# A change to a kernel

A Trainium2 kernel in raw Bass. Each change is traced through the code before it is run; then its result is given, and at the end why.

## The inputs

From the reference program:

~~~python
kernel_name = 'mk_decoder_postln_d1_seqx_r8_9a57c4'
~~~

The reference program's inputs, by name, type and shape:

~~~text
x: float32 [2, 256, 512]
ctx_4096: float32 [2, 512, 512]
L0_attn_ln_w: float32 [512]
L0_attn_ln_b: float32 [512]
L0_attn_Wq: float32 [512, 512]
L0_attn_Wk: float32 [128, 512]
L0_attn_Wv: float32 [128, 512]
L0_attn_Wo: float32 [512, 512]
L0_xattn_x1_scale: float32 [1]
L0_xattn_x1_zp: float32 [1]
L0_xattn_x2_scale: float32 [1]
L0_xattn_x2_zp: float32 [1]
L0_ffn_gate_qweight: int32 [64, 1376]
L0_ffn_gate_scales: float32 [4, 1376]
L0_ffn_gate_qzeros: int32 [4, 172]
L0_ffn_gate_g_idx: int32 [512]
L0_ffn_up_qweight: int32 [64, 1376]
L0_ffn_up_scales: float32 [4, 1376]
L0_ffn_up_qzeros: int32 [4, 172]
L0_ffn_up_g_idx: int32 [512]
L0_ffn_down_qweight: int32 [172, 512]
L0_ffn_down_scales: float32 [10, 512]
L0_ffn_down_qzeros: int32 [10, 64]
L0_ffn_down_g_idx: int32 [1376]
~~~

## The kernel

This version passes the check below. Parts that the changes do not touch are left out, as marked.

~~~python
from contextlib import ExitStack
import concourse.bass as bass
from concourse import mybir
F32, BF16, FP16, I32 = mybir.dt.float32, mybir.dt.bfloat16, mybir.dt.float16, mybir.dt.int32
ALU, ACT, AX = mybir.AluOpType, mybir.ActivationFunctionType, mybir.AxisListType
P = 128
B, S, D = 2, 256, 512
TILES = B * S // P
TPB = S // P
DC = D // P
HEADS, KV, DH = 32, 8, 16
REP = HEADS // KV
QB_BLOCKS, K_BLOCKS = HEADS // 2, KV // 2
QK = (HEADS + KV) * DH
CST_TRIG, CST_CODE, CST_SEL, CST_END = P, P + 2 * S, 4 * P + 2 * S, 4 * P + 2 * S + 2
WQ, WK, WV = 0, HEADS * DH, (HEADS + KV) * DH
WALL = (HEADS + 2 * KV) * DH
SET = 8
SETS = HEADS // SET
PAIRS = SET // 2
INTER = 1376
FC = -(-INTER // P)
GU, GD = D // P, INTER // P
MAGIC = 12582912.0
QB = 127.0
LN_EPS = 1e-5
ACT_MIN = 1e-5
PIECES = [(0, 512), (512, 512), (1024, INTER - 1024)]
def fwidth(j):
    return min(P, INTER - j * P)
def down_rows(j):
    if j < 8:
        return j, 8
    if j < 10:
        return 1024 + (j - 8), 2
    return 1280, 1
def gather_units():
    return [("gu", (m, c, p)) for p in range(len(PIECES)) for m in (1, 0) for c in range(DC)] + \
           [("down", j) for j in range(FC)]
def post_steps(b):
    return [(k, b) for k in ("attn_max", "attn_round", "attn_T", "attn_proj", "attn_ln", "ln_round", "ln_T",
                             "ctx_mm", "ctx_ln", "x2_T")]
SLOTS = B * SETS * PAIRS
MAX_LEAD = 8
SPLIT_END_AT = 4
CTX_REST_AT = 12
GU_SLOTS = 16
POST_FIRST, POST_END = 2, 8
DOWN_FIRST = 4
FFN_FIRST, FFN_EARLY = 8, 8
FILL = (1, 1, 0, 2, 1, 1, 1, 1, 1, 2)
DOWN_EARLY = 1
DOWN_CUTS = [(0, 4), (4, 8), (8, FC)]
def spread(steps, first, last):
    return [(first + n * (last - first) // len(steps), step) for n, step in enumerate(steps)]
def make_plan():
    ctx = [("ctx_op", (b, part, k)) for b in range(B) for part in range(2) for k in range(4)]
    plan = [("const", 0), ("wsum", 0), ("ln1_stats", 0), ("ln1", 0), ("trig", 0), ("xqT", 0), ("xqT", 1), ("indices", 0), ("wscale", 0),
            ("weights", 0), ("ln1_stats", 1), ("qkv", 0), ("v", 0), ("qkv", 1), ("v", 1), ("wosum", 0), ("ln1", 1),
            ("dup", 0), ("dup", 1), ("qkT", 0), ("qkT", 1), ("xqT", 2), ("xqT", 3), ("qkv", 2), ("v", 2), ("qkv", 3), ("v", 3),
            ("wo", 0)] + [("onehots", n) for n in range(3)] + ctx[:4] + [("dup", 2), ("dup", 3), ("qkT", 2), ("qkT", 3)] + ctx[4:8] + \
           [("scale_power", n) for n in range(3)] + [("split", 0), ("ints", 0)]
    ctx = ctx[8:]
    maxima = [("max", (s, q, pair)) for s in range(B * SETS) for q in range(TPB) for pair in range(PAIRS)]
    def max_steps(first, last):
        out = []
        for kind, (s, q, pair) in maxima[first:last]:
            out.append((kind, (s, q, pair)))
            if (q, pair) == (0, 0) and s >= 1:
                out.append(("maxT", s - 1))
            if pair == PAIRS - 1:
                out.append(("max_end", (s, q)))
        if first < len(maxima) <= last:
            out.append(("maxT", B * SETS - 1))
        return out
    extra = {z: [] for z in range(SLOTS + 1)}
    gather = gather_units()
    gu, down = gather[:6 * 4], gather[6 * 4:]
    half = SLOTS // B
    for z, step in spread(gu, 0, GU_SLOTS) + spread(post_steps(0), half + POST_FIRST, half + POST_END) + \
            spread(down, max(GU_SLOTS, half + DOWN_FIRST), SLOTS):
        extra[z].append(step)
    ffn = [("ffn", (0, j)) for j in range(FC)]
    for z, step in spread(ffn[:FFN_EARLY], half + FFN_FIRST, SLOTS):
        extra[z].append(step)
    ffn = ffn[FFN_EARLY:]
    lead = max_steps(0, 2 * MAX_LEAD)
    for n, step in enumerate(lead):
        plan += [step]
        if n == SPLIT_END_AT:
            plan += [("split_end", 0)]
        elif n == CTX_REST_AT:
            plan += ctx
    for z in range(SLOTS):
        ms = max_steps(2 * (z + MAX_LEAD), 2 * (z + MAX_LEAD) + 2)
        st, e, values = [("st", (z // 2, z % 2))], [x for x in extra[z] if x[0] != "ffn"], []
        if z % 2 == 0 and z >= 2:
            values += [("pv", z // 2 - 1)]
        if z % PAIRS == 1 and z > PAIRS:
            values += [("norm", z // PAIRS - 1)]
        inner = [x for x in extra[z] if x[0] == "ffn"]
        if inner:
            plan += inner + values + st + e[:1] + ms + e[1:]
        else:
            plan += ms[:1] + st + e[:1] + ms[1:] + values + e[1:]
        if z in (8, 9):
            plan += [("ctx_sum", z - 8)]
    plan += [("pv", SLOTS // 2 - 1), ("norm", B * SETS - 1)]
    post = post_steps(1)
    fill = ffn[:]
    for u in range(TPB):
        fill += [("down_mm", (0, u, c)) for c in range(3)] + [("down_out", (0, u))]
    for n, step in enumerate(post):
        plan += [step] + fill[:FILL[n]]
        fill = fill[FILL[n]:]
# ... lines 116 to 122 left out
    out, late = [], []
    for step in plan:
        if step[0] in ("gu", "down"):
            out += late + [("pre", step)]
            late = [step]
        elif step[0] in ("max", "norm", "attn_max", "attn_proj", "ctx_mm"):
            out += [step] + late
            late = []
        elif step[0] in ("st", "ffn", "down_mm"):
# ... lines 132 to 136 left out
def decoder_layer(nc, x, ctx, wT, woT, ln_w, ln_b, qscal, gidx, sc_all, zq_all, qg, qu, qd, cst, shifts, out):
    plan = make_plan()
    with ExitStack() as stack:
        def sb(name, shape, dt):
            return stack.enter_context(nc.sbuf_tensor(name, shape, dt))
        def sem(name):
            return stack.enter_context(nc.semaphore(name))
        state = sb("state", [P, TILES, D], F32)
        gb = sb("gb", [P, 2, D], F32)
        attn = gb
        tmp = sb("tmp", [P, TPB, 2, D], F32)
        region_a = sb("region_a", [P, FC * 2 * S], F32)
        w_raw = region_a[:, 0:DC * WALL].rearrange("p (c n) -> p c n", c=DC)
        wo_raw = region_a[:, DC * WALL:DC * (WALL + D)].rearrange("p (c n) -> p c n", c=DC)
        s_f32 = region_a[:, 0:INTER]
# ... lines 152 to 166 left out
        turn = down_rest[:, :, :].rearrange("p a n -> p (a n)")
        rot = [turn[:, n * QK:(n + 1) * QK] for n in range(2)]
        turned = [turn[:, (2 + n) * QK:(3 + n) * QK] for n in range(2)]
# ... lines 170 to 180 left out
        onehotT = w_up_flat[:, 3 * INTER - 19 * P // 2:3 * INTER].bitcast(BF16).rearrange("p (k r) -> p k r", k=19)
        ctx_raw = w_gu[:, 0, 0:3, :].rearrange("p c n -> p (c n)")[:, 0:B * DC * D].rearrange(
            "p (b c n) -> p b c n", b=B, c=DC)
        packed = [w_gu[:, m, DC - 1, :].bitcast(I32) for m in range(2)]
        packed_down = sb("packed_down", [P, 3, D], I32)
        nibbles = sb("nibbles", [P, 2, 512], I32)
        nib16 = sb("nib16", [P, 2, 512], BF16)
        s_rows = sb("s_rows", [P, INTER], BF16)
        z_rows = sb("z_rows", [P, INTER], BF16)
        trig = sb("trig", [P, TPB, 2 * DH], F32)
# ... lines 191 to 194 left out
        ident = sb("ident", [P, P], F32)
# ... lines 196 to 199 left out
        gixf = sb("gixf", [P, 3, 19], F32)
        shift = sb("shift", [P, DC + FC], I32)
        maxT = sb("maxT", [P, 4, S], FP16)
        small = sb("small", [P, 64], F32)
        stats = sb("stats", [P, TILES, 8], F32)
        mv = sb("mv", [P, TILES, 4], F32)
        rstd = sb("rstd", [P, TILES], F32)
        amax = sb("amax", [P, TPB, 4], F32)
        row_s = sb("row_s", [P, TILES, 4], F32)
# ... lines 209 to 214 left out
        rowcode = probs_flat[:, 2 * D:2 * D + 3 * P].rearrange("p (m r) -> p m r", m=3)
# ... lines 216 to 220 left out
        def w_halves(m, c, piece):
            n0, nn = PIECES[piece]
            both = w_gu[:, m, c, n0:n0 + nn].bitcast(FP16)
            return both[:, 0:nn], both[:, nn:2 * nn]
        def tmp16(u):
            return tmp[:, u, 0, 0:D // 2].bitcast(BF16)
        magic = small[:, 0:1]
        half_neg = small[:, 1:2]
        top, mid, unmagic = small[:, 2:3], small[:, 3:4], small[:, 36:37]
        row_sum = small[:, 37:41]
        inv_n = small[:, 4:8]
        wsum = small[:, 8:12]
        wmean = small[:, 12:16]
        wscale = small[:, 16:20]
# ... lines 235 to 244 left out
        st_bank = stack.enter_context(nc.psum_tensor("st_bank", [P, 4, 512], F32))
        dve_bank = [stack.enter_context(nc.psum_tensor(f"dve_bank{i}", [P, 512], F32)) for i in range(2)]
        pv_bank = stack.enter_context(nc.psum_tensor("pv_bank", [P, 512], F32))
        act_bank = stack.enter_context(nc.psum_tensor("act_bank", [P, 512], F32))
        in_x, in_w, in_wo = [sem(f"in_x{b}") for b in range(B)], sem("in_w"), sem("in_wo")
        in_gb, in_cst, in_s = sem("in_gb"), sem("in_cst"), sem("in_s")
        in_ctx, in_q, in_sc = [sem(f"in_ctx{b}") for b in range(B)], sem("in_q"), sem("in_sc")
        in_qd, in_trig = sem("in_qd"), sem("in_trig")
# ... lines 253 to 256 left out
        abank_full, abank_done = sem("abank_full"), sem("abank_done")
        wsum_ready, wscale_ready, w_scaled = sem("wsum_ready"), sem("wscale_ready"), sem("w_scaled")
        w_ready = sem("w_ready")
        const_ready = sem("const_ready")
        var_ready, rstd_ready = sem("var_ready"), sem("rstd_ready")
        norm_ready, scaled_ready = sem("norm_ready"), sem("scaled_ready")
        vscale_ready, fold_ready, gain_ready = sem("vscale_ready"), sem("fold_ready"), sem("gain_ready")
        rowq_ready = sem("rowq_ready")
# ... lines 265 to 267 left out
        wosum_ready, woscale_ready, wo_scaled, wo_ready = (sem(f"wo_{n}") for n in ("sum", "scale", "scaled", "ready"))
        ctx_step, ctx_ready = sem("ctx_step"), sem("ctx_ready")
# ... lines 270 to 275 left out
        onehotT_ready, srows_ready = sem("onehotT_ready"), sem("srows_ready")
# ... lines 277 to 286 left out
        units = gather_units()
        st_items, n = {}, 0
        for kind, i in plan:
# ... lines 290 to 293 left out
        for kind, i in plan:
# ... lines 295 to 301 left out
        def wait_taken(eng, item):
            eng.wait_ge(pair_free[item % 2], item // 2 + 1)
        def wait_exp(eng, n, part):
            wait_taken(eng, st_items["st", (n, part)])
        block = stack.enter_context(nc.Block())
        taken = {}
        n = 0
        for kind, i in plan:
# ... lines 310 to 313 left out
        def unit_size(unit):
            kind, i = unit
            return (P, PIECES[i[2]][1]) if kind == "gu" else (fwidth(i), D)
        class Ring:
            def __init__(self, slots):
                self.n, self.slots = 0, slots
            def fill(self, eng, free):
                if self.n >= self.slots:
                    eng.wait_ge(free, self.n - self.slots + 1)
                self.n += 1
                return (self.n - 1) % self.slots
            def take(self, eng, full):
                self.n += 1
                eng.wait_ge(full, self.n)
                return (self.n - 1) % self.slots
        class Pairs:
            def __init__(self):
                self.n = 0
            def fill(self, pe):
                if self.n >= 2:
                    pe.wait_ge(pair_free[self.n % 2], self.n // 2)
                self.n += 1
                return (self.n - 1) % 2
            def take(self, eng=None):
                self.n += 1
                if eng is not None:
                    eng.wait_ge(pair_full, self.n)
                return (self.n - 1) % 2
        @block.sync
        def _(sp):
            xt = x.rearrange("b (u p) d -> p (b u) d", p=P)
            sp.dma_start(state[:, 0:TPB, :], xt[:, 0:TPB, :]).then_inc(in_x[0], 16)
            sp.dma_start(gb[:, 0, :], ln_w.partition_broadcast(P)).then_inc(in_gb, 16)
            sp.dma_start(gb[:, 1, :], ln_b.partition_broadcast(P)).then_inc(in_gb, 16)
            sp.dma_start(ident[:, :], cst[:, 0:P]).then_inc(in_cst, 16)
            sp.dma_start(w_raw, wT).then_inc(in_w, 16)
            sp.dma_start(state[:, TPB:, :], xt[:, TPB:, :]).then_inc(in_x[1], 16)
            sp.dma_start(wo_raw, woT).then_inc(in_wo, 16)
            sp.dma_start(trig_rows, cst[0:DH, CST_TRIG:CST_CODE]).then_inc(in_trig, 16)
            sp.dma_start(scal[:, :], qscal).then_inc(in_s, 16)
            sp.dma_start(shift[:, :], shifts).then_inc(in_s, 16)
            sp.dma_start(gix[:, :], gidx).then_inc(in_s, 16)
            sp.dma_start(is_gu, cst[:, CST_SEL:CST_END]).then_inc(in_s, 16)
            sp.dma_start(zq[96:P, :], zq_all).then_inc(in_sc, 16)
            sp.dma_start(rowcode[:, :, :], cst[:, CST_CODE:CST_SEL]).then_inc(in_s, 16)
            for kind, i in plan:
                if kind == "weights":
                    for b in range(B):
                        sp.dma_start(ctx_raw[:, b, :, :], ctx[:, b, :, :]).then_inc(in_ctx[b], 16)
                if kind == "wo":
                    sp.wait_ge(wo_ready, 1)
                    sp.dma_start(s_f32[0:96, :], sc_all).then_inc(in_sc, 16)
                    sp.dma_start(packed[0], qg).then_inc(in_q, 16)
                    sp.dma_start(packed[1], qu).then_inc(in_q, 16)
                    sp.dma_start(packed_down[:, :, :], qd).then_inc(in_qd, 16)
                if kind == "down_out":
                    b, u = i
                    t = TPB * b + u
                    sp.wait_ge(out_ready, t + 1)
                    sp.dma_start(out.rearrange("b (u p) d -> p (b u) d", p=P)[:, t, :],
                                 state[:, t, :]).then_inc(stored, 16)
            sp.wait_ge(stored, 16 * TILES)
        @block.tensor
        def _(pe):
            ring, aring, pairs = Ring(2), Ring(1), Pairs()
            rows_done = [0]
            def transpose_rows(k, t=None):
                if t is None:
                    rows_done[0] += 1
                    pe.wait_ge(rowq_ready, rows_done[0])
                else:
                    pe.wait_ge(x1_cast, t + 1)
                aring.fill(pe, abank_done)
                dst = act_bank[:, 0:D // 2].bitcast(BF16)
                src = tmp16(k)
                for c in range(DC):
                    last = pe.transpose(dst[:, c * P:(c + 1) * P], src[:, c * P:(c + 1) * P], ident16[:, :])
                last.then_inc(abank_full, 1)
            for kind, i in plan:
                if kind == "wscale":
                    pe.wait_ge(wsum_ready, 3)
                    k = ring.fill(pe, bank_free)
                    pe.matmul(dve_bank[k][:, 0:3], ones[:, :], wsum[:, 0:3], start=True, stop=True).then_inc(bank_full, 1)
                if kind == "wo":
                    pe.wait_ge(wosum_ready, 1)
                    k = ring.fill(pe, bank_free)
                    pe.matmul(dve_bank[k][:, 0:1], ones[:, :], wsum[:, 3:4], start=True, stop=True).then_inc(bank_full, 1)
                if kind == "trig":
                    pe.wait_ge(in_cst, 16)
# ... lines 403 to 409 left out
                if kind == "xqT":
                    if i == 0:
                        pe.wait_ge(const_ready, 1)
                    transpose_rows(i % TPB)
                if kind == "qkv":
                    t = i
                    pe.wait_ge(w_ready, 1)
                    pe.wait_ge(abank_done, taken["xqT", t, t])
                    a = pairs.fill(pe)
                    for kc in range(DC):
# ... lines 420 to 534 left out
                if kind == "pv":
# ... lines 536 to 538 left out
                    if n == 0:
                        pe.wait_ge(abank_done, taken["v", TILES - 1, TILES - 1])
# ... lines 541 to 560 left out
                if kind == "attn_T":
                    for u in range(TPB):
                        transpose_rows(u)
                if kind == "attn_proj":
                    for u in range(TPB):
                        t = TPB * i + u
                        pe.wait_ge(wo_ready, 1)
                        pe.wait_ge(abank_done, taken["attn_T", i, u])
                        k = ring.fill(pe, bank_free)
                        for kc in range(DC):
# ... lines 571 to 573 left out
                if kind == "ln_T":
                    for u in range(TPB):
                        transpose_rows(u, TPB * i + u)
                if kind == "ctx_mm":
                    for u in range(TPB):
                        t = TPB * i + u
                        pe.wait_ge(abank_done, taken["ln_T", i, u])
                        k = ring.fill(pe, bank_free)
                        for kc in range(DC):
# ... lines 583 to 635 left out
        def _(act):
            aring, pairs = Ring(1), Pairs()
            rows_scaled = [0]
            def scale_rows(src):
                for u in range(TPB):
                    rows_scaled[0] += 1
                    act.wait_ge(norm_ready, rows_scaled[0])
                    act.activation(tmp[:, u, 1, :], src(u), ACT.Copy, scale=amax[:, u, 2:3]).then_inc(scaled_ready, 1)
            def evacuate_rows(t):
                aring.take(act, abank_full)
                act.activation(rowT[:, :, t * P:(t + 1) * P],
                               act_bank[:, 0:D // 2].bitcast(BF16).rearrange("p (c t) -> p c t", c=DC),
                               ACT.Copy).then_inc(abank_done, 1)
            def cast(n):
                kk, nn = unit_size(units[n])
                act.wait_ge(unpacked, n + 1)
                if n >= 2:
                    wait_taken(act, st_items[units[n - 2]])
                act.activation(nib16[0:kk, n % 2, 0:nn], nibbles[0:kk, n % 2, 0:nn], ACT.Copy).then_inc(nib_ready, 1)
            for kind, i in plan:
# ... lines 656 to 691 left out
                if kind == "v":
# ... lines 693 to 695 left out
                    act.activation(v_rows[:, i, :, 0:DH], act_bank[:, 0:P].rearrange("p (g d) -> p g d", g=KV),
                                   ACT.Copy, scale=row_s[:, i, 1:2]).then_inc(abank_done, 1)
                if kind == "ctx_op":
                    b, part, k = i
                    raw, quantised = (m[:, b, 2 * part:2 * part + 2, :] for m in (ctx_raw, ctx_q))
                    if k == 0:
                        act.wait_ge(in_ctx[b], 16)
                        act.wait_ge(const_ready, 2)
                    else:
                        act.wait_ge(ctx_step, 3 * (2 * b + part) + k)
                    if k == 0:
                        act.activation(raw, raw, ACT.Relu, scale=inv_s[:, 1:2], bias=scal[:, 3:4]).then_inc(ctx_step, 1)
                    if k == 1:
                        act.activation(raw, raw, ACT.Identity, bias=magic).then_inc(ctx_step, 1)
                    if k == 2:
                        act.activation(raw, raw, ACT.Relu, scale=-1.0, bias=top).then_inc(ctx_step, 1)
                    if k == 3:
                        act.activation(quantised, raw, ACT.Identity, scale=-1.0, bias=mid).then_inc(ctx_ready, 1)
                if kind == "onehots":
                    n0, n1 = 8 * i, min(19, 8 * i + 8)
                    aring.take(act, abank_full)
                    act.activation(onehot[:, n0:n1, :],
                                   act_bank[:, :].bitcast(BF16).rearrange("p (k r) -> p k r", r=P)[:, 0:n1 - n0, :],
                                   ACT.Copy).then_inc(abank_done, 1)
                if kind == "split":
                    act.wait_ge(in_sc, 32)
# ... lines 722 to 799 left out
        def _(pool):
            n = 0
            steps = [0]
            def done(ins):
                steps[0] += 1
                ins.then_inc(pool_step, 1)
                pool.wait_ge(pool_step, steps[0])
# ... lines 807 to 811 left out
            pool.wait_ge(const_ready, 1)
            for kind, i in plan:
# ... lines 814 to 829 left out
                if kind == "indices":
# ... lines 831 to 839 left out
                    for m, (c0, c1) in enumerate(((0, DC), (DC, 2 * DC), (2 * DC, 19))):
                        done(pool.tensor_tensor(onehotT[:, c0:c1, :], rowcode[:, m, :].unsqueeze(1).to_broadcast([P, c1 - c0, P]),
                                                f[:, 0, c0:c1].unsqueeze(2).to_broadcast([P, c1 - c0, P]), ALU.subtract))
                    done(pool.tensor_scalar(onehotT, onehotT, 0.0, None, ALU.is_equal))
                    pool.sem_inc(onehotT_ready, 1)
                    done(pool.memset(s_rows[96:P, :].bitcast(F32), 0.0))
                    done(pool.memset(z_rows[0:96, :].bitcast(F32), 0.0))
                if kind == "split":
                    pool.wait_ge(s_split, 2)
                    pool.tensor_tensor(s_rest[0:96, :], s_f32[0:96, :], s_part[0:96, :], ALU.subtract).then_inc(s_rest_ready, 1)
                    pool.wait_ge(s_rest_ready, 1)
                if kind == "ints":
# ... lines 852 to 864 left out
        def _(dve):
            ring = Ring(2)
            steps, lns, scaled = [0], [0], [0]
            def link(*instructions):
                for ins in instructions:
                    steps[0] += 1
                    ins.then_inc(dve_step, 1)
                dve.wait_ge(dve_step, steps[0])
            def statistics(tiles):
                link(*[dve.bn_stats(stats[:, t, 0:6], state[:, t, :]) for t in tiles])
                link(*[dve.bn_aggr(mv[:, t, 0:2], stats[:, t, 0:6]) for t in tiles])
                for t in tiles:
                    dve.tensor_scalar(mv[:, t, 2:3], mv[:, t, 1:2], LN_EPS, None, ALU.add).then_inc(var_ready, 1)
                lns[0] += len(tiles)
            def normalise(tiles):
                dve.wait_ge(rstd_ready, lns[0])
                link(*[dve.tensor_scalar(state[:, t, :], state[:, t, :], mv[:, t, 0:1], rstd[:, t:t + 1],
                                         ALU.subtract, ALU.mult) for t in tiles])
# ... lines 883 to 896 left out
            def row_scales(tiles):
                dve.wait_ge(abank_done, taken["trig", 0, 0])
                link(*[dve.tensor_tensor(row_s[:, t, 1:2], row_s[:, t, 0:1], wmean[:, 2:3], ALU.mult) for t in tiles],
                     *[dve.tensor_scalar(trig_s[:, t, :], trig[:, t % TPB, :], row_s[:, t, 0:1], qk_gain, ALU.mult, ALU.mult)
                       for t in tiles])
                dve.sem_inc(vscale_ready, 1)
            def quantise_rows(tiles, src):
                link(*[dve.tensor_reduce(amax[:, u, 0:1], src(u), AX.X, ALU.max, apply_absolute_value=True) for u in range(TPB)])
                link(*[dve.tensor_scalar(row_s[:, t, 0:1], amax[:, u, 0:1], ACT_MIN, 1.0 / QB, ALU.max, ALU.mult)
                       for u, t in enumerate(tiles)])
            for kind, i in plan:
                if kind == "const":
# ... lines 909 to 913 left out
                    dve.wait_ge(in_cst, 16)
# ... lines 915 to 919 left out
                    dve.sem_inc(const_ready, 1)
                if kind == "wscale":
                    k = ring.take(dve, bank_full)
                    link(dve.tensor_tensor(wmean[:, 0:3], dve_bank[k][:, 0:3], inv_n[:, 0:3], ALU.mult))
                    dve.tensor_scalar(wmean[:, 0:3], wmean[:, 0:3], 1e-5, None, ALU.max).then_inc(bank_free, 1)
                    dve.wait_ge(bank_free, ring.n)
                    dve.reciprocal(wscale[:, 0:3], wmean[:, 0:3]).then_inc(wscale_ready, 1)
                    dve.scalar_tensor_tensor(out=qk_fold, in0=wmean[:, 0:1], scalar=float(DH) ** -0.5, in1=wmean[:, 1:2],
                                             op0=ALU.mult, op1=ALU.mult).then_inc(fold_ready, 1)
                    dve.wait_ge(in_s, 80)
# ... lines 930 to 934 left out
                    dve.scalar_tensor_tensor(out=ss_off12, in0=ss_off1, scalar=float(D), in1=off2,
                                             op0=ALU.mult, op1=ALU.mult).then_inc(const_ready, 1)
                    dve.wait_ge(gain_ready, 1)
                    row_scales(range(TPB))
                if kind == "weights":
                    for n, (a, e) in enumerate(((WQ, WK), (WK, WV), (WV, WALL))):
                        dve.wait_ge(w_scaled, n + 1)
                        link(dve.tensor_scalar(w_q[:, :, a:e], w_raw[:, :, a:e], MAGIC, MAGIC, ALU.add, ALU.subtract))
                        last = dve.tensor_scalar(w_q[:, :, a:e], w_q[:, :, a:e], 1.0, -1.0, ALU.min, ALU.max)
                    last.then_inc(w_ready, 1)
                    dve.tensor_tensor(sel[:, :, :], ones[:, :].unsqueeze(1).to_broadcast([P, REP, P]),
                                      is_max.unsqueeze(2).to_broadcast([P, REP, P]), ALU.mult).then_inc(sel_ready, 1)
                if kind == "wo":
                    k = ring.take(dve, bank_full)
                    link(dve.tensor_tensor(wmean[:, 3:4], dve_bank[k][:, 0:1], inv_n[:, 3:4], ALU.mult))
                    dve.tensor_scalar(wmean[:, 3:4], wmean[:, 3:4], 1e-5, None, ALU.max).then_inc(bank_free, 1)
                    dve.wait_ge(bank_free, ring.n)
                    dve.reciprocal(wscale[:, 3:4], wmean[:, 3:4]).then_inc(woscale_ready, 1)
# ... lines 953 to 958 left out
                if kind == "ln1":
# ... lines 960 to 962 left out
                    if b >= 1:
                        dve.wait_ge(abank_done, taken["xqT", TPB * b - 1, TPB * b - 1])
                    link(*[dve.scalar_tensor_tensor(out=tmp[:, u, 1, :], in0=state[:, t, :], scalar=mv[:, t, 0:1],
                                                    in1=gb[:, 0, :], op0=ALU.subtract, op1=ALU.mult)
                           for u, t in enumerate(tiles)])
                    dve.wait_ge(rstd_ready, lns[0])
                    link(*[dve.scalar_tensor_tensor(out=tmp[:, u, 0, :], in0=tmp[:, u, 1, :], scalar=rstd[:, t:t + 1],
                                                    in1=gb[:, 1, :], op0=ALU.mult, op1=ALU.add) for u, t in enumerate(tiles)])
                    quantise_rows(tiles, lambda u: tmp[:, u, 0, :])
                    for u, t in enumerate(tiles):
                        link(dve.reciprocal(amax[:, u, 2:3], row_s[:, t, 0:1]))
                    link(*[dve.tensor_scalar(tmp[:, u, 1, :], tmp[:, u, 0, :], amax[:, u, 2:3], None, ALU.mult) for u in range(TPB)])
                    for u in range(TPB):
                        dve.tensor_scalar(tmp16(u), tmp[:, u, 1, :], MAGIC, MAGIC, ALU.add, ALU.subtract).then_inc(rowq_ready, 1)
# ... lines 977 to 1184 left out
def kernel(**inputs):
# ... lines 1186 to 1189 left out
    def pack(m):
        return np.ascontiguousarray(m.reshape(-1, P, m.shape[1]).transpose(1, 0, 2))
    part = np.arange(P)
# ... lines 1193 to 1226 left out
    qd = a["L0_ffn_down_qweight"]
    qd = np.ascontiguousarray(qd.reshape(INTER // 8, D // 8, 8).transpose(0, 2, 1)).reshape(INTER // 8, D)
# ... lines 1229 to 1247 left out
    args = [nc.dram_tensor(n, v.shape, mybir.dt.from_np(v.dtype), kind="ExternalInput").ap() for n, v in arrays.items()]
    out = nc.dram_tensor("out", (B, S, D), F32, kind="ExternalOutput").ap()
# ... lines 1250 to 1253 left out
~~~

## The check

Each version is built for the chip and then run in the instruction-level simulator with its race detector on. The run must end, and the outputs must be finite and agree with the reference within bounds. A version can fail by a data race, a semaphore race, a deadlock, NaN or inf, wrong values, a read of memory that it has not written, or a refusal by the build. The simulator fills memory that was never written with NaN and refuses most reads of bytes that still belong to an earlier tile. The race detector takes semaphore waits and drains, with what follows from them, as order. Queue order serves between TensorE's matmuls and transposes, except in the row-tile case below; on another engine it does not order a compute instruction's write after an earlier compute instruction's read, whatever the distance. It also counts as data races, when nothing orders them, two engines on one PSUM bank and 32-partition quadrant, reads included; two matmuls from different row tiles of one tiling mode into one bank and quadrant; and two Pool instructions in which different Q7 cores both read or both write the same 16 partitions, the cores being counted from each operand's start partition. A wait on an engine's compute instruction covers its earlier compute instructions. Most reads of SBUF or PSUM bytes last written under another tensor's name are refused, padding included.

## Change 1, to the kernel above

~~~diff
--- before.py
+++ after.py
@@ -40,77 +40,75 @@
 def post_steps(b):
     return [(k, b) for k in ("attn_max", "attn_round", "attn_T", "attn_proj", "attn_ln", "ln_round", "ln_T",
                              "ctx_mm", "ctx_ln", "x2_T")]
-SLOTS = B * SETS * PAIRS
+SLOTS = SETS * PAIRS
 MAX_LEAD = 8
-SPLIT_END_AT = 4
-CTX_REST_AT = 12
-GU_SLOTS = 16
-POST_FIRST, POST_END = 2, 8
-DOWN_FIRST = 4
-FFN_FIRST, FFN_EARLY = 8, 8
-FILL = (1, 1, 0, 2, 1, 1, 1, 1, 1, 2)
+GU_EARLY = 14
+FILL = (1, 1, 1, 1, 1, 1, 1, 1, 1, 2)
 DOWN_EARLY = 1
 DOWN_CUTS = [(0, 4), (4, 8), (8, FC)]
 def spread(steps, first, last):
     return [(first + n * (last - first) // len(steps), step) for n, step in enumerate(steps)]
-def make_plan():
-    ctx = [("ctx_op", (b, part, k)) for b in range(B) for part in range(2) for k in range(4)]
-    plan = [("const", 0), ("wsum", 0), ("ln1_stats", 0), ("ln1", 0), ("trig", 0), ("xqT", 0), ("xqT", 1), ("indices", 0), ("wscale", 0),
-            ("weights", 0), ("ln1_stats", 1), ("qkv", 0), ("v", 0), ("qkv", 1), ("v", 1), ("wosum", 0), ("ln1", 1),
-            ("dup", 0), ("dup", 1), ("qkT", 0), ("qkT", 1), ("xqT", 2), ("xqT", 3), ("qkv", 2), ("v", 2), ("qkv", 3), ("v", 3),
-            ("wo", 0)] + [("onehots", n) for n in range(3)] + ctx[:4] + [("dup", 2), ("dup", 3), ("qkT", 2), ("qkT", 3)] + ctx[4:8] + \
-           [("scale_power", n) for n in range(3)] + [("split", 0), ("ints", 0)]
-    ctx = ctx[8:]
-    maxima = [("max", (s, q, pair)) for s in range(B * SETS) for q in range(TPB) for pair in range(PAIRS)]
+def attention(b, lead_extra, slot_extra):
+    maxima = [("max", (s, q, pair)) for s in range(SETS * b, SETS * (b + 1)) for q in range(TPB) for pair in range(PAIRS)]
     def max_steps(first, last):
         out = []
         for kind, (s, q, pair) in maxima[first:last]:
             out.append((kind, (s, q, pair)))
-            if (q, pair) == (0, 0) and s >= 1:
+            if (q, pair) == (0, 0) and s > SETS * b:
                 out.append(("maxT", s - 1))
             if pair == PAIRS - 1:
                 out.append(("max_end", (s, q)))
         if first < len(maxima) <= last:
-            out.append(("maxT", B * SETS - 1))
+            out.append(("maxT", SETS * (b + 1) - 1))
         return out
-    extra = {z: [] for z in range(SLOTS + 1)}
-    gather = gather_units()
-    gu, down = gather[:6 * 4], gather[6 * 4:]
-    half = SLOTS // B
-    for z, step in spread(gu, 0, GU_SLOTS) + spread(post_steps(0), half + POST_FIRST, half + POST_END) + \
-            spread(down, max(GU_SLOTS, half + DOWN_FIRST), SLOTS):
-        extra[z].append(step)
-    ffn = [("ffn", (0, j)) for j in range(FC)]
-    for z, step in spread(ffn[:FFN_EARLY], half + FFN_FIRST, SLOTS):
-        extra[z].append(step)
-    ffn = ffn[FFN_EARLY:]
-    lead = max_steps(0, 2 * MAX_LEAD)
-    for n, step in enumerate(lead):
-        plan += [step]
-        if n == SPLIT_END_AT:
-            plan += [("split_end", 0)]
-        elif n == CTX_REST_AT:
-            plan += ctx
+    plan = []
+    for n in range(2 * MAX_LEAD):
+        plan += max_steps(n, n + 1) + lead_extra.get(n, [])
+    n0 = b * SLOTS // 2
     for z in range(SLOTS):
         ms = max_steps(2 * (z + MAX_LEAD), 2 * (z + MAX_LEAD) + 2)
-        st, e, values = [("st", (z // 2, z % 2))], [x for x in extra[z] if x[0] != "ffn"], []
+        st, e = [("st", (n0 + z // 2, z % 2))], slot_extra.get(z, [])
+        values = []
         if z % 2 == 0 and z >= 2:
-            values += [("pv", z // 2 - 1)]
+            values += [("pv", n0 + z // 2 - 1)]
         if z % PAIRS == 1 and z > PAIRS:
-            values += [("norm", z // PAIRS - 1)]
-        inner = [x for x in extra[z] if x[0] == "ffn"]
-        if inner:
-            plan += inner + values + st + e[:1] + ms + e[1:]
-        else:
-            plan += ms[:1] + st + e[:1] + ms[1:] + values + e[1:]
-        if z in (8, 9):
-            plan += [("ctx_sum", z - 8)]
-    plan += [("pv", SLOTS // 2 - 1), ("norm", B * SETS - 1)]
-    post = post_steps(1)
-    fill = ffn[:]
+            values += [("norm", SETS * b + z // PAIRS - 1)]
+        plan += ms[:1] + st + e[:1] + ms[1:] + values + e[1:]
+    return plan + [("pv", n0 + SLOTS // 2 - 1), ("norm", SETS * (b + 1) - 1)]
+def gather_slots(steps, first, last):
+    out = {}
+    for z, step in spread(steps, first, last):
+        out.setdefault(z, []).append(step)
+    return out
+def make_plan():
+    relu, clip, cast = ([("ctx_op", (b, part, k)) for b in range(B) for part in range(2)] for k in range(3))
+    units = gather_units()
+    gu, down = units[:2 * DC * len(PIECES)], units[2 * DC * len(PIECES):]
+    plan = [("const", 0), ("wsum", 0), ("ln1_stats", 0), ("ident", 0), ("ln1", 0), ("wscale", 0), ("ln1_round", 0), ("trig", 0),
+            ("xqT", 0), ("xqT", 1), ("weights", 0), ("ln1_stats", 1), ("indices", 0), ("wosum", 0), ("onehotT", 0), ("ctx_consts", 0),
+            ("qkv", 0), ("v", 0), ("qkv", 1), ("v", 1)] + relu[:2] + [("dup", 0), ("dup", 1), ("qkT", 0), ("qkT", 1)]
+    lead = {0: clip[:2], 1: [("onehots", n) for n in range(3)], 2: cast[:2], 3: [("wo", 0)], 4: relu[2:],
+            5: [("scale_power", 0)], 6: [("scale_power", 1)], 7: [("scale_power", 2), ("split", 0)], 8: [("ints", 0)],
+            9: clip[2:], 12: [("split_end", 0)], 15: cast[2:]}
+    early = gather_slots(gu[:GU_EARLY], 0, SLOTS)
+    early[4].append(("ctx_sum", 0))
+    early[6].append(("ctx_sum", 1))
+    plan += attention(0, lead, early)
+    late = [gu[n:n + 1] for n in range(GU_EARLY, len(gu))]
+    second = {"attn_max": late[0], "attn_round": [("ln1", 1)], "attn_T": late[1], "attn_proj": late[2], "attn_ln": [],
+              "ln_round": [("ln1_round", 1), ("xqT", 2), ("xqT", 3)], "ln_T": late[3] + late[4],
+              "ctx_mm": [("qkv", 2), ("v", 2), ("qkv", 3), ("v", 3)], "ctx_ln": [("dup", 2), ("dup", 3)],
+              "x2_T": [("qkT", 2), ("qkT", 3)]}
+    for step in post_steps(0):
+        plan += [step] + second[step[0]]
+    ffn = [("ffn", (0, j)) for j in range(FC)]
+    lead = gather_slots(ffn[:4] + late[5] + late[6] + late[7], 0, 2 * MAX_LEAD)
+    slots = gather_slots(late[8] + late[9] + down[:1] + ffn[4:6] + down[1:4] + ffn[6:8] + down[4:7] + ffn[8:9] + down[7:], 0, SLOTS)
+    plan += attention(1, lead, slots)
+    fill = ffn[9:]
     for u in range(TPB):
         fill += [("down_mm", (0, u, c)) for c in range(3)] + [("down_out", (0, u))]
-    for n, step in enumerate(post):
+    for n, step in enumerate(post_steps(1)):
         plan += [step] + fill[:FILL[n]]
         fill = fill[FILL[n]:]
     plan += fill
@@ -143,8 +141,8 @@
             return stack.enter_context(nc.semaphore(name))
         state = sb("state", [P, TILES, D], F32)
         gb = sb("gb", [P, 2, D], F32)
-        attn = gb
         tmp = sb("tmp", [P, TPB, 2, D], F32)
+        attn = tmp[:, :, 1, :]
         region_a = sb("region_a", [P, FC * 2 * S], F32)
         w_raw = region_a[:, 0:DC * WALL].rearrange("p (c n) -> p c n", c=DC)
         wo_raw = region_a[:, DC * WALL:DC * (WALL + D)].rearrange("p (c n) -> p c n", c=DC)
@@ -166,6 +164,7 @@
         w_down += [down_rest[:, j, :] for j in range(FC - DOWN_EARLY)]
         turn = down_rest[:, :, :].rearrange("p a n -> p (a n)")
         rot = [turn[:, n * QK:(n + 1) * QK] for n in range(2)]
+        ln1_tmp = [tmp, turn[:, 0:2 * TPB * D].rearrange("p (u a d) -> p u a d", u=TPB, a=2)]
         turned = [turn[:, (2 + n) * QK:(3 + n) * QK] for n in range(2)]
         halves = [turn[:, (4 + 2 * n) * QK:(6 + 2 * n) * QK].bitcast(FP16).rearrange("p (k a d) -> p k a d", a=4, d=DH)
                   for n in range(2)]
@@ -205,6 +204,7 @@
         mv = sb("mv", [P, TILES, 4], F32)
         rstd = sb("rstd", [P, TILES], F32)
         amax = sb("amax", [P, TPB, 4], F32)
+        amax1 = sb("amax1", [P, TPB, 4], F32)
         row_s = sb("row_s", [P, TILES, 4], F32)
         mrow = sb("mrow", [P, TPB, SET], F32)
         mhalf = sb("mhalf", [P, TPB, P], FP16)
@@ -224,6 +224,8 @@
             return both[:, 0:nn], both[:, nn:2 * nn]
         def tmp16(u):
             return tmp[:, u, 0, 0:D // 2].bitcast(BF16)
+        def ln1_16(b, u):
+            return ln1_tmp[b][:, u, 0, 0:D // 2].bitcast(BF16)
         magic = small[:, 0:1]
         half_neg = small[:, 1:2]
         top, mid, unmagic = small[:, 2:3], small[:, 3:4], small[:, 36:37]
@@ -266,14 +268,15 @@
         q_stacked, qk_stacked = sem("q_stacked"), sem("qk_stacked")
         v_cleared, m_cleared, sel_ready = sem("v_cleared"), sem("m_cleared"), sem("sel_ready")
         wosum_ready, woscale_ready, wo_scaled, wo_ready = (sem(f"wo_{n}") for n in ("sum", "scale", "scaled", "ready"))
-        ctx_step, ctx_ready = sem("ctx_step"), sem("ctx_ready")
+        ctx_step, ctx_clipped, ctx_ready = sem("ctx_step"), sem("ctx_clipped"), sem("ctx_ready")
+        ident_ready, ctx_const_ready = sem("ident_ready"), sem("ctx_const_ready")
         m_ready = sem("m_ready")
         probs_used = sem("probs_used")
         oT_ready, attn_ready = sem("oT_ready"), sem("attn_ready")
         high_w, low_w = sem("high_w"), sem("low_w")
         smax_ready, power_ready, x2_halved, x2_split = sem("smax_ready"), sem("power_ready"), sem("x2_halved"), sem("x2_split")
         s_powered = sem("s_powered")
-        onehotT_ready, srows_ready = sem("onehotT_ready"), sem("srows_ready")
+        index_ready, onehotT_ready, srows_ready = sem("index_ready"), sem("onehotT_ready"), sem("srows_ready")
         x1_ready, x1_scaled, x1_rounded, x1_cast = sem("x1_ready"), sem("x1_scaled"), sem("x1_rounded"), sem("x1_cast")
         x2_ready = sem("x2_ready")
         tanh_ready, h_ready = sem("tanh_ready"), sem("h_ready")
@@ -356,16 +359,14 @@
             sp.dma_start(is_gu, cst[:, CST_SEL:CST_END]).then_inc(in_s, 16)
             sp.dma_start(zq[96:P, :], zq_all).then_inc(in_sc, 16)
             sp.dma_start(rowcode[:, :, :], cst[:, CST_CODE:CST_SEL]).then_inc(in_s, 16)
+            for b in range(B):
+                sp.dma_start(ctx_raw[:, b, :, :], ctx[:, b, :, :]).then_inc(in_ctx[b], 16)
+            sp.dma_start(packed[0], qg).then_inc(in_q, 16)
+            sp.dma_start(packed[1], qu).then_inc(in_q, 16)
+            sp.dma_start(packed_down[:, :, :], qd).then_inc(in_qd, 16)
+            sp.wait_ge(w_ready, 1)
+            sp.dma_start(s_f32[0:96, :], sc_all).then_inc(in_sc, 16)
             for kind, i in plan:
-                if kind == "weights":
-                    for b in range(B):
-                        sp.dma_start(ctx_raw[:, b, :, :], ctx[:, b, :, :]).then_inc(in_ctx[b], 16)
-                if kind == "wo":
-                    sp.wait_ge(wo_ready, 1)
-                    sp.dma_start(s_f32[0:96, :], sc_all).then_inc(in_sc, 16)
-                    sp.dma_start(packed[0], qg).then_inc(in_q, 16)
-                    sp.dma_start(packed[1], qu).then_inc(in_q, 16)
-                    sp.dma_start(packed_down[:, :, :], qd).then_inc(in_qd, 16)
                 if kind == "down_out":
                     b, u = i
                     t = TPB * b + u
@@ -377,7 +378,7 @@
         def _(pe):
             ring, aring, pairs = Ring(2), Ring(1), Pairs()
             rows_done = [0]
-            def transpose_rows(k, t=None):
+            def transpose_rows(src, t=None):
                 if t is None:
                     rows_done[0] += 1
                     pe.wait_ge(rowq_ready, rows_done[0])
@@ -385,12 +386,12 @@
                     pe.wait_ge(x1_cast, t + 1)
                 aring.fill(pe, abank_done)
                 dst = act_bank[:, 0:D // 2].bitcast(BF16)
-                src = tmp16(k)
                 for c in range(DC):
                     last = pe.transpose(dst[:, c * P:(c + 1) * P], src[:, c * P:(c + 1) * P], ident16[:, :])
                 last.then_inc(abank_full, 1)
             for kind, i in plan:
                 if kind == "wscale":
+                    pe.wait_ge(const_ready, 1)
                     pe.wait_ge(wsum_ready, 3)
                     k = ring.fill(pe, bank_free)
                     pe.matmul(dve_bank[k][:, 0:3], ones[:, :], wsum[:, 0:3], start=True, stop=True).then_inc(bank_full, 1)
@@ -409,8 +410,8 @@
                     last.then_inc(abank_full, 1)
                 if kind == "xqT":
                     if i == 0:
-                        pe.wait_ge(const_ready, 1)
-                    transpose_rows(i % TPB)
+                        pe.wait_ge(ident_ready, 1)
+                    transpose_rows(ln1_16(i // TPB, i % TPB))
                 if kind == "qkv":
                     t = i
                     pe.wait_ge(w_ready, 1)
@@ -536,8 +537,8 @@
                     n = i
                     s, kc = n // TPB, n % TPB
                     b, g0 = s // SETS, (SET * (s % SETS)) // REP
-                    if n == 0:
-                        pe.wait_ge(abank_done, taken["v", TILES - 1, TILES - 1])
+                    if n % (SETS * TPB) == 0:
+                        pe.wait_ge(abank_done, taken["v", TPB * b + TPB - 1, TPB * b + TPB - 1])
                     if kc == 0 and s >= 1:
                         pe.wait_ge(oT_ready, s)
                     wait_exp(pe, n, 0)
@@ -560,7 +561,7 @@
                     last.then_inc(bank_full, 1)
                 if kind == "attn_T":
                     for u in range(TPB):
-                        transpose_rows(u)
+                        transpose_rows(tmp16(u))
                 if kind == "attn_proj":
                     for u in range(TPB):
                         t = TPB * i + u
@@ -573,7 +574,7 @@
                         last.then_inc(bank_full, 1)
                 if kind == "ln_T":
                     for u in range(TPB):
-                        transpose_rows(u, TPB * i + u)
+                        transpose_rows(tmp16(u), TPB * i + u)
                 if kind == "ctx_mm":
                     for u in range(TPB):
                         t = TPB * i + u
@@ -700,17 +701,11 @@
                     raw, quantised = (m[:, b, 2 * part:2 * part + 2, :] for m in (ctx_raw, ctx_q))
                     if k == 0:
                         act.wait_ge(in_ctx[b], 16)
-                        act.wait_ge(const_ready, 2)
-                    else:
-                        act.wait_ge(ctx_step, 3 * (2 * b + part) + k)
-                    if k == 0:
+                        act.wait_ge(ctx_const_ready, 1)
                         act.activation(raw, raw, ACT.Relu, scale=inv_s[:, 1:2], bias=scal[:, 3:4]).then_inc(ctx_step, 1)
-                    if k == 1:
-                        act.activation(raw, raw, ACT.Identity, bias=magic).then_inc(ctx_step, 1)
                     if k == 2:
-                        act.activation(raw, raw, ACT.Relu, scale=-1.0, bias=top).then_inc(ctx_step, 1)
-                    if k == 3:
-                        act.activation(quantised, raw, ACT.Identity, scale=-1.0, bias=mid).then_inc(ctx_ready, 1)
+                        act.wait_ge(ctx_clipped, 2 * b + part + 1)
+                        act.activation(quantised, raw, ACT.Identity, bias=unmagic).then_inc(ctx_ready, 1)
                 if kind == "onehots":
                     n0, n1 = 8 * i, min(19, 8 * i + 8)
                     aring.take(act, abank_full)
@@ -809,6 +804,8 @@
             pool.wait_ge(v_cleared, 1)
             pool.memset(mhalf[:, :, :].rearrange("p q x -> p (q x)").bitcast(F32), 0.0).then_inc(m_cleared, 1)
             pool.wait_ge(m_cleared, 1)
+            done(pool.memset(s_rows[96:P, :].bitcast(F32), 0.0))
+            done(pool.memset(z_rows[0:96, :].bitcast(F32), 0.0))
             pool.wait_ge(const_ready, 1)
             for kind, i in plan:
                 if kind in ("ln1_stats", "attn_proj", "ctx_mm", "down_out"):
@@ -837,13 +834,7 @@
                     done(pool.tensor_tensor(f[:, 2, :], f[:, 0, :], f[:, 1, :], ALU.add))
                     for cols, g in ((gu_cols, GU), (d_cols, GD)):
                         done(pool.tensor_scalar(f[:, 0, cols], f[:, 2, cols], 0.0, float(g - 1), ALU.max, ALU.min))
-                    for m, (c0, c1) in enumerate(((0, DC), (DC, 2 * DC), (2 * DC, 19))):
-                        done(pool.tensor_tensor(onehotT[:, c0:c1, :], rowcode[:, m, :].unsqueeze(1).to_broadcast([P, c1 - c0, P]),
-                                                f[:, 0, c0:c1].unsqueeze(2).to_broadcast([P, c1 - c0, P]), ALU.subtract))
-                    done(pool.tensor_scalar(onehotT, onehotT, 0.0, None, ALU.is_equal))
-                    pool.sem_inc(onehotT_ready, 1)
-                    done(pool.memset(s_rows[96:P, :].bitcast(F32), 0.0))
-                    done(pool.memset(z_rows[0:96, :].bitcast(F32), 0.0))
+                    pool.sem_inc(index_ready, 1)
                 if kind == "split":
                     pool.wait_ge(s_split, 2)
                     pool.tensor_tensor(s_rest[0:96, :], s_f32[0:96, :], s_part[0:96, :], ALU.subtract).then_inc(s_rest_ready, 1)
@@ -900,7 +891,7 @@
                      *[dve.tensor_scalar(trig_s[:, t, :], trig[:, t % TPB, :], row_s[:, t, 0:1], qk_gain, ALU.mult, ALU.mult)
                        for t in tiles])
                 dve.sem_inc(vscale_ready, 1)
-            def quantise_rows(tiles, src):
+            def quantise_rows(tiles, src, amax=amax):
                 link(*[dve.tensor_reduce(amax[:, u, 0:1], src(u), AX.X, ALU.max, apply_absolute_value=True) for u in range(TPB)])
                 link(*[dve.tensor_scalar(row_s[:, t, 0:1], amax[:, u, 0:1], ACT_MIN, 1.0 / QB, ALU.max, ALU.mult)
                        for u, t in enumerate(tiles)])
@@ -911,13 +902,15 @@
                          dve.memset(ones[:, :], 1.0), dve.memset(ones16[:, :], 1.0),
                          dve.memset(inv_n[:, 0:1], 1.0 / (HEADS * DH * D)), dve.memset(inv_n[:, 1:3], 1.0 / (KV * DH * D)),
                          dve.memset(inv_n[:, 3:4], 1.0 / (D * D)))
+                    dve.sem_inc(const_ready, 1)
+                if kind == "ident":
                     dve.wait_ge(in_cst, 16)
                     link(dve.tensor_copy(ident16[:, :], ident[:, :]), dve.tensor_copy(identh[:, :], ident[:, :]),
                          dve.tensor_tensor(sel_sum, ident[:, 0:2 * REP], ident[:, P // 2:P // 2 + 2 * REP], ALU.add))
                     parts = sel_sum.rearrange("p (r a) -> p r a", a=2)
                     link(dve.scalar_tensor_tensor(out=is_max, in0=parts[:, :, 0], scalar=-1.0, in1=parts[:, :, 1],
                                                   op0=ALU.mult, op1=ALU.subtract))
-                    dve.sem_inc(const_ready, 1)
+                    dve.sem_inc(ident_ready, 1)
                 if kind == "wscale":
                     k = ring.take(dve, bank_full)
                     link(dve.tensor_tensor(wmean[:, 0:3], dve_bank[k][:, 0:3], inv_n[:, 0:3], ALU.mult))
@@ -926,6 +919,7 @@
                     dve.reciprocal(wscale[:, 0:3], wmean[:, 0:3]).then_inc(wscale_ready, 1)
                     dve.scalar_tensor_tensor(out=qk_fold, in0=wmean[:, 0:1], scalar=float(DH) ** -0.5, in1=wmean[:, 1:2],
                                              op0=ALU.mult, op1=ALU.mult).then_inc(fold_ready, 1)
+                if kind == "ctx_consts":
                     dve.wait_ge(in_s, 80)
                     link(dve.reciprocal(inv_s[:, 0:1], scal[:, 0:1]), dve.reciprocal(inv_s[:, 1:2], scal[:, 2:3]),
                          dve.tensor_scalar(off1, scal[:, 1:2], -1.0, 128.0, ALU.mult, ALU.add),
@@ -933,15 +927,28 @@
                          dve.tensor_tensor(ss, scal[:, 0:1], scal[:, 2:3], ALU.mult))
                     link(dve.tensor_tensor(ss_off1, ss, off1, ALU.mult), dve.tensor_tensor(ss_off2, ss, off2, ALU.mult))
                     dve.scalar_tensor_tensor(out=ss_off12, in0=ss_off1, scalar=float(D), in1=off2,
-                                             op0=ALU.mult, op1=ALU.mult).then_inc(const_ready, 1)
-                    dve.wait_ge(gain_ready, 1)
-                    row_scales(range(TPB))
+                                             op0=ALU.mult, op1=ALU.mult).then_inc(ctx_const_ready, 1)
+                if kind == "ctx_op" and i[2] == 1:
+                    b, part, k = i
+                    raw = ctx_raw[:, b, 2 * part:2 * part + 2, :]
+                    dve.wait_ge(ctx_step, 2 * b + part + 1)
+                    dve.tensor_scalar(raw, raw, 255.0, MAGIC, ALU.min, ALU.add).then_inc(ctx_clipped, 1)
+                if kind == "onehotT":
+                    dve.wait_ge(index_ready, 1)
+                    parts = []
+                    for m, (c0, c1) in enumerate(((0, DC), (DC, 2 * DC), (2 * DC, 19))):
+                        parts.append(dve.tensor_tensor(onehotT[:, c0:c1, :], rowcode[:, m, :].unsqueeze(1).to_broadcast([P, c1 - c0, P]),
+                                                       gixf[:, 0, c0:c1].unsqueeze(2).to_broadcast([P, c1 - c0, P]), ALU.is_equal))
+                    link(*parts)
+                    dve.sem_inc(onehotT_ready, 1)
                 if kind == "weights":
                     for n, (a, e) in enumerate(((WQ, WK), (WK, WV), (WV, WALL))):
                         dve.wait_ge(w_scaled, n + 1)
                         link(dve.tensor_scalar(w_q[:, :, a:e], w_raw[:, :, a:e], MAGIC, MAGIC, ALU.add, ALU.subtract))
                         last = dve.tensor_scalar(w_q[:, :, a:e], w_q[:, :, a:e], 1.0, -1.0, ALU.min, ALU.max)
                     last.then_inc(w_ready, 1)
+                    dve.wait_ge(gain_ready, 1)
+                    row_scales(range(TPB))
                     dve.tensor_tensor(sel[:, :, :], ones[:, :].unsqueeze(1).to_broadcast([P, REP, P]),
                                       is_max.unsqueeze(2).to_broadcast([P, REP, P]), ALU.mult).then_inc(sel_ready, 1)
                 if kind == "wo":
@@ -960,20 +967,23 @@
                     b = i
                     tiles = range(TPB * b, TPB * b + TPB)
                     dve.wait_ge(in_gb, 32)
-                    if b >= 1:
-                        dve.wait_ge(abank_done, taken["xqT", TPB * b - 1, TPB * b - 1])
-                    link(*[dve.scalar_tensor_tensor(out=tmp[:, u, 1, :], in0=state[:, t, :], scalar=mv[:, t, 0:1],
+                    y = ln1_tmp[b]
+                    link(*[dve.scalar_tensor_tensor(out=y[:, u, 1, :], in0=state[:, t, :], scalar=mv[:, t, 0:1],
                                                     in1=gb[:, 0, :], op0=ALU.subtract, op1=ALU.mult)
                            for u, t in enumerate(tiles)])
-                    dve.wait_ge(rstd_ready, lns[0])
-                    link(*[dve.scalar_tensor_tensor(out=tmp[:, u, 0, :], in0=tmp[:, u, 1, :], scalar=rstd[:, t:t + 1],
+                    dve.wait_ge(rstd_ready, TPB * (b + 1))
+                    link(*[dve.scalar_tensor_tensor(out=y[:, u, 0, :], in0=y[:, u, 1, :], scalar=rstd[:, t:t + 1],
                                                     in1=gb[:, 1, :], op0=ALU.mult, op1=ALU.add) for u, t in enumerate(tiles)])
-                    quantise_rows(tiles, lambda u: tmp[:, u, 0, :])
+                    quantise_rows(tiles, lambda u: y[:, u, 0, :], amax1)
                     for u, t in enumerate(tiles):
-                        link(dve.reciprocal(amax[:, u, 2:3], row_s[:, t, 0:1]))
-                    link(*[dve.tensor_scalar(tmp[:, u, 1, :], tmp[:, u, 0, :], amax[:, u, 2:3], None, ALU.mult) for u in range(TPB)])
-                    for u in range(TPB):
-                        dve.tensor_scalar(tmp16(u), tmp[:, u, 1, :], MAGIC, MAGIC, ALU.add, ALU.subtract).then_inc(rowq_ready, 1)
+                        link(dve.reciprocal(amax1[:, u, 2:3], row_s[:, t, 0:1]))
+                if kind == "ln1_round":
+                    b = i
+                    tiles = range(TPB * b, TPB * b + TPB)
+                    y = ln1_tmp[b]
+                    link(*[dve.tensor_scalar(y[:, u, 1, :], y[:, u, 0, :], amax1[:, u, 2:3], None, ALU.mult) for u in range(TPB)])
+                    for u in range(TPB):
+                        dve.tensor_scalar(ln1_16(b, u), y[:, u, 1, :], MAGIC, MAGIC, ALU.add, ALU.subtract).then_inc(rowq_ready, 1)
                     if b >= 1:
                         row_scales(tiles)
                 if kind == "qkv":
~~~

### Trace

1. Hunks in order.
   - `make_plan`: one attention pass per batch, `SLOTS` is now 16, with new kinds `ident`, `ln1_round`, `onehotT`, `ctx_consts`.
   - `attn` moves from `gb` to `tmp[:, :, 1, :]`.
   - `ln1_tmp[1]` is laid over `turn[:, 0:2048]`; `amax1` and `ln1_16` are new.
   - New semaphores: `ctx_clipped`, `ident_ready`, `ctx_const_ready`, `index_ready`.
   - SP: context and packed DMAs lose their waits; the `s_f32` load waits on `w_ready` instead of `wo_ready`.
   - PE: `transpose_rows` takes a source, waits move to `const_ready` and `ident_ready`, and the `pv` wait becomes per batch.
   - ACT: context steps 1 and 3 are gone.
   - Pool: two memsets move to the front; the one-hot work leaves.
   - DVE: one-hots, clip, constants, `row_scales` and the two halves of `ln1`.

2. Plan arithmetic. HEADS 32 and SET 8 give SETS 4 and PAIRS 4, so 16 slots. Each batch has 4*2*4 = 32 maxima. The lead takes 0..15; slot 0 takes 16,17; slot 7 takes 30,31 and appends `maxT` 3 (or 7), since 30 < 32 <= 32. Slot 8 slices nothing, and 32 < 32 is false, so `maxT` is not repeated. Batch 1 has n0 = 8: `st` 8..15, `pv` 8..14 inside and 15 at the end. Norms fall at z = 5, 9, 13 and the tail, giving 4,5,6,7. Each item appears once.

3. Does `early[4].append` meet a missing key? z = n*16//14 gives 0,1,2,3,4,5,6,8..., so 4 and 6 exist.

4. Gather against FFN. Gate/up has 24 units, eight per piece. `late` holds ten, indices 14..23. Units 14..18 go in the post steps, 19..21 in the lead, 22 and 23 in the slots. `ffn` 0..3 needs columns 0:512, units 0..7. `ffn` 4..7 needs units up to 15. `ffn` 8 covers 1024:1152 and needs 16..23, which precede it. `fill` holds ffn 9,10. The gather order is unchanged, so `units[n - 2]` in `cast` still names an earlier item. The reordering tail of `make_plan` is partly left out.

5. `rowq_ready` counting. DVE order: `ln1_round` 0 gives 1,2; `attn_round` 0 gives 3,4; `ln1_round` 1 gives 5,6; batch 1's `attn_round` follows. PE takes `xqT` 0,1, then `attn_T` 0 twice, then `xqT` 2,3. The order agrees. `ln_T` uses `x1_cast` and does not count.

6. `rstd_ready`. By batch 1's `ln1`, `lns[0]` is 4 and the explicit wait is TPB*(1+1) = 4; at batch 0 it is 2. The statistics of `attn_ln` come after `ln1` 1 in DVE order. The mean and rstd of tiles 2,3 sit in their own columns, so they survive the attention pass.

7. Does `ln1_tmp[1]` collide with `rot` and `turned`? QK = 640: `rot` covers 0:1280, `turned` 1280:2560. `ln1` 1 comes after batch 0's attention, whose scores depend on the stacked q and k of tiles 0,1; DVE reaches it only after waiting on PE results that descend from them. In the other direction, `ln1_16(1,0)` is 0:256 and `ln1_16(1,1)` is 1024:1280. Tile 2 may write `rot[0]` (0:640) after `qkv` 2, which waits for `xqT` 2's evacuation. Tile 2 writes 640:1280 as well, and `qkv` 2 stands behind `xqT` 3 in PE's queue. `turned[0]` starts at 1280, past the last live bf16 row. The alias is clean.

8. `attn` over `tmp`. `ln1_round` 0 reads `tmp[:, u, 1, :]` last, in the instruction that increments `rowq_ready`; PE waits on it before `xqT`, and the first norm consumes PE's `pv`, so the chain closes. `scale_rows` becomes in place, one instruction reading and writing the same elements. Batch 1's first norm follows batch 0's `ln_round` through `x1_cast`, PE, then `pv`. Could FFN use `tmp` as scratch while norm writes it? Earlier, FFN fill ran between batch 1's post steps, which themselves use `tmp`, so FFN scratch there is implausible. `gb` is now only read after its load.

9. Constants. PE waits `const_ready` 1 before reading `ones`; `ident16` and `identh` follow `ident_ready` at `xqT` 0, and later PE transposes are behind that wait. The `trig` step waits `in_cst` for the fp32 identity. `is_max` is linked and read by DVE itself. The printed `const_ready` 2 waiter is replaced by `ctx_const_ready`. Whether another sits in left-out lines cannot be seen.

10. Start-up cycle check. DVE runs `ln1`, then `wscale`, which needs PE's matmul, needing `wsum_ready` 3, which precedes. ACT scales weights for DVE's `w_scaled` waits, then `ln1_round` feeds `xqT` and ACT evacuates. `gain_ready` follows `fold_ready`, issued before `ln1_round`. `row_scales` runs after `weights` and before `v` 0. No cycle appears.

11. One-hots. DVE waits `index_ready`, incremented after Pool's `done` waits. Pool formerly read `rowcode` itself in this step, so its `in_s` wait had to cover all five loads, 80; DVE inherits that. Equality of two fp32 operands written as bf16 0 or 1 is legal, with both inputs starting at partition 0. `link` precedes `onehotT_ready`.

12. Context. ACT makes relu(x/s + z), `ctx_step` 1..4. DVE waits 2*b+part+1 and writes min(y,255)+MAGIC. ACT waits `ctx_clipped` and adds `unmagic`. The old chain gave `mid` - relu(`top` - ...). Equality requires `unmagic` to carry the same 128 offset; its memset is left out. The offsets `off1` and `off2` both use 128, consistent with a shared value. The casts finish at lead 15, before the slots let gate writes reach `ctx_raw`. `onehotT` starts at 2912 in the up block, chunk 2 column 160, and its reads end at lead 1.

13. SP loads. WALL = 768, so `w_raw` is 0:3072 and `s_f32` 0:1376. `w_ready` is raised after every read of `w_raw`, so this load is safe. `wo_raw` at 3072:5120 is untouched by it. The placement of `s_part` and `s_rest` is left out; `split` stands at lead 7 and `wo` at 3, with the `scale_power` exchange between. `in_sc` no longer implies `wo_ready`; this is the thinnest point. `packed` (chunk 3), `ctx_raw` (gate chunks 0..2) and `onehotT` are disjoint.

14. `pv` waits at n = 0 and 8 for `v` 1 and `v` 3. The V scale of batch 1 comes from `ln1_round` 1, before `v` 2 on every queue. Pool's early memsets precede its later increments and go through `done`. `amax1` costs 32 bytes.

15. No printed line yields a fault. What remains is unseen: scratch over `wo_raw`, the `unmagic` value, aliases of `w_q`. The riskiest new access is `ln1_tmp[1]` over `turn`, closed by `qkv` 2 standing behind `xqT` 2 and 3 in PE's queue. The forecast is a pass, with a data race around the relocated loads as the main alternative.

Verdict before the run: it passes the check (chance of passing: 74 in 100).

### Result

The version passed the check. It also gave the right result on a Trainium2 chip.

## Why change 1 passed

A near version deadlocked:

~~~text
DeadlockException: Deadlock detected!
simulate(): machine quiescent with 9 timeline(s) still parked — deadlock:
  Core 0: ACT waits for PE, PE waits for ACT.
  Core 0: ACT is stuck at I-1963 (Activation, kernel.py:749): pair_full (Sem115) is 10 and must be >= 11. PE I-348 (Matmult, kernel.py:533) would add 1, but comes 12 instructions after I-334, where PE is stuck; 64 more instructions would add to it.
  Core 0: PE is stuck at I-334 (EventSemaphore, just before kernel.py:549): abank_done (Sem121) is 10 and must be >= 20. ACT I-1984 (Activation, kernel.py:743) would add 1, but comes 13 instructions after I-1963, where ACT is stuck; 21 more instructions would add to it.
[cut]
~~~

From that version to this one:

~~~diff
--- before.py
+++ after.py
@@ -538,6 +538,6 @@
                     s, kc = n // TPB, n % TPB
                     b, g0 = s // SETS, (SET * (s % SETS)) // REP
-                    if n == 0:
-                        pe.wait_ge(abank_done, taken["v", TILES - 1, TILES - 1])
+                    if n % (SETS * TPB) == 0:
+                        pe.wait_ge(abank_done, taken["v", TPB * b + TPB - 1, TPB * b + TPB - 1])
                     if kc == 0 and s >= 1:
                         pe.wait_ge(oT_ready, s)
~~~

The change moves `("v", 2)` and `("v", 3)` behind batch 0's whole attention pass: they now stand after `("ctx_mm", 0)` in `second`. The place most easily broken is PE's wait before the first `pv`. In the earlier plan every `v` step preceded attention, so `if n == 0` with `taken["v", TILES - 1, TILES - 1]` asked only for evacuations already queued. In the new plan that wait would ask ACT for the evacuation of tile 3, which needs PE's own later `qkv` and `v` matmuls.

The new line asks at n = 0 for `taken["v", TPB * b + TPB - 1, TPB * b + TPB - 1]`, tile 1, whose step precedes batch 0's attention. At n = 8 it asks for tile 3, placed before `attention(1, ...)`.

The near version keeps the old wait. Its message shows PE stuck with `abank_done` at 10 where 20 is needed. ACT would add to it, but is stuck on `pair_full`, 10 where 11 is needed; that increment comes 12 PE instructions after the blocked wait. Each engine's next increment lies behind its own wait. The rule comes from the code and the message: a queue executes its waits in order, so a wait may not need work that depends on later instructions of the same queue.

The trace in hindsight. The forecast was right. Step 14 names the deciding lines, "`pv` waits at n = 0 and 8 for `v` 1 and `v` 3", but treats them as a V-scale matter and does not state the cycle an unchanged `n == 0` wait would make; step 10 tests cycles only at start-up. Step 1 is false in saying that the context DMAs lose their waits: the old SP code issued them at `weights` with no wait, and of the two only the packed loads stood behind `wo_ready`. Step 8 goes beyond the printed lines in "`scale_rows` becomes in place": that holds for a caller that passes `attn`, but the source is the argument `src(u)` and the callers are left out. Steps 7, 8, 12, 13 and 15 lean on left-out lines; the FFN scratch in step 8 is a guess. The pass settles, for the simulator, the doubts about `unmagic`, scratch near `wo_raw`, and a leftover `const_ready` wait; the separate chip run gave the right result.

To carry over. When a plan change moves producer steps behind a consumer phase, recheck each wait whose count names the last tile: everything that count needs must be issued before the wait on the waiting engine's own queue.
